# A change to a kernel

A Trainium2 kernel in raw Bass for eight cores. Each change is traced through the code before it is run; then its result is given, and at the end why.

## The inputs

From the reference program:

~~~python
kernel_name = 'mk_decoder_postln_d2_seqx_r8_5637a0'
~~~

The reference program's inputs, by name, type and shape, before any split over the cores:

~~~text
x: float32 [32, 64, 128]
ctx_1024: float32 [32, 64, 128]
mask_BxS2_bf1: bool [32, 64]
L0_attn_Wq: float32 [128, 128]
L0_attn_bq: float32 [128]
L0_attn_Wk: float32 [128, 128]
L0_attn_bk: float32 [128]
L0_attn_Wv: float32 [128, 128]
L0_attn_bv: float32 [128]
L0_xattn_Wq: float32 [128, 128]
L0_xattn_bq: float32 [128]
L0_xattn_Wk: float32 [128, 128]
L0_xattn_bk: float32 [128]
L0_xattn_Wv: float32 [128, 128]
L0_xattn_bv: float32 [128]
L0_xattn_Wo: float32 [128, 128]
L0_xattn_bo: float32 [128]
L0_ffn_Wq: float32 [128, 128]
L0_ffn_bq: float32 [128]
L0_ffn_Wk: float32 [128, 128]
L0_ffn_bk: float32 [128]
L0_ffn_Wv: float32 [128, 128]
L0_ffn_bv: float32 [128]
L0_ffn_Wo: float32 [128, 128]
L0_ffn_bo: float32 [128]
L0_ffn_Wg: float32 [128, 8]
L0_ffn_bg: float32 [8]
L0_ffn_W1: float32 [8, 128, 512]
L0_ffn_b1: float32 [8, 512]
L0_ffn_W2: float32 [8, 512, 128]
L0_ffn_b2: float32 [8, 128]
L1_attn_w_qkv: float32 [128, 384]
L1_attn_b_qkv: float32 [384]
L1_attn_w_out: float32 [128, 128]
L1_attn_b_out: float32 [128]
L1_xattn_Wq: float32 [128, 128]
L1_xattn_bq: float32 [128]
L1_xattn_Wk: float32 [128, 128]
L1_xattn_bk: float32 [128]
L1_xattn_Wv: float32 [128, 128]
L1_xattn_bv: float32 [128]
L1_xattn_Wo: float32 [128, 128]
L1_xattn_bo: float32 [128]
L1_xattn_g0: float32 [128]
L1_xattn_b0: float32 [128]
L1_xattn_g1: float32 [128]
L1_xattn_b1: float32 [128]
L1_ffn_router_w: float32 [8, 128]
L1_ffn_w_gate: float32 [8, 256, 128]
L1_ffn_w_up: float32 [8, 256, 128]
L1_ffn_w_down: float32 [8, 128, 256]
~~~

## The kernel

This version passes the check below. Parts that the changes do not touch are left out, as marked.

~~~python
from contextlib import ExitStack
import concourse.bass as bass
from concourse import mybir
F32 = mybir.dt.float32
F16 = mybir.dt.float16
BF16 = mybir.dt.bfloat16
U8 = mybir.dt.uint8
ALU = mybir.AluOpType
ACT = mybir.ActivationFunctionType
AX = mybir.AxisListType.X
P = 128
D = 128
SEQ = 64
BATCH = 32
CORES = 8
CORE_SEQS = BATCH // CORES
TOKENS = CORE_SEQS * SEQ
TILES = TOKENS // P
PAIR = P // SEQ
HEADS = 16
HD = D // HEADS
GROUPS = 4
GH = HEADS // GROUPS
HALF = HEADS // 2 * SEQ
VW = HD + 1
E = 8
D0 = 512 // P
F1 = 256 // P
INNER = (D0, F1)
BANK = 512
RING = 4
HIDDEN = 6
Y_RING = (2, 4)
BIASES, BIASED = 8, 3
GATING = {2: "max", 4: "gates", 5: "residuals"}
ROWS_AT = 12
LAG = 4
EPS = 1e-5
MHA_SCALE = float(HD) ** -0.5
ONE_SCALE = float(D) ** -0.5
ROPE_SCALE = 0.125
MASKED = -1e8
ATT = [["0q", "0k", "0v", "row 0v"],
# ... lines 44 to 47 left out
def att_width(name):
    return E if "gate" in name else D
W_OF = {}
W_PARTS = [0]
# ... lines 52 to 55 left out
        at += att_width(name)
    W_PARTS.append(at)
W_ATT = W_PARTS[-1]
W_UP0 = 0
W_DN0 = W_UP0 + E * D0 * D
W_GA1 = W_DN0 + E * D0 * D
W_UP1 = W_GA1 + E * F1 * D
W_DN1 = W_UP1 + E * F1 * D
W_MIX = W_DN1 + E * F1 * D
LOAD, PART = 2048, 512
COLS = ["0q", "0k", "0q partner", "0k partner", "m0k", "m2k", "m0q", "m1q", "m2q", "1q", "1k", "m1k", "m0v", "m1v"]
C_OF = {name: n for n, name in enumerate(COLS)}
C_B1 = len(COLS)
N_COLS = C_B1 + E * D0
K_ID, K_ROPE, K_BLOCK = 0, P, P + SEQ
K_SIGN = K_BLOCK + GH
K_IOTA = K_SIGN + 1
K_ROPE_Q = K_IOTA + E
N_CONST = K_ROPE_Q + SEQ
H_X, H_CONST = 0, TOKENS
H_COLS = H_CONST + N_CONST
N_HEAD = H_COLS + N_COLS
CLOCK = {"start": (14, 0), "x0T": (1, 1), "o0": (0, 1), "v2ctx": (1, 5), "xT": (1, 1), "m0.o": (0, 0),
         "m1.o": (0, 0), "m2.o": (0, 8), "oT": (2, 0), "m2.oT": (2, 2), "m0.w": (1, 5), "m1.w": (1, 5), "v1": (0, 3), "o1": (0, 1), "w1": (0, 1), "zT": (0, 1),
         "m2.w": (0, 4), "x6T": (1, 1), "y": (6, 4), "s": (0, 3), "sA": (0, 1)}
NORMS = [(0, "lb.a", 2), (1, "lb.stats", 1), (1, "lb.var", 1), (1, "lb.a", 2), (0, "lb", 1), (1, "lb", 2), (0, "l4.var", 1), (0, "l4.ve", 1), (1, "l4.ve", 1)]
class Signal:
    def __init__(self, sem, steps, inc=1):
        self.sem, self.steps, self.inc, self.given = sem, list(steps), inc, 0
        self.value = {x: (n + 1) * inc for n, x in enumerate(self.steps)}
        assert len(self.value) == len(self.steps)
    def after(self, step):
        return self.sem, self.value[step]
    def done(self, step):
        assert self.steps[self.given] == step, (self.steps[self.given], step)
        self.given += 1
        return self.sem, self.inc
def in_quarters(i, hb):
    return i == 1 and hb == 1
def by_head(i, hb):
    return i == 0 and hb == 0
def tensor_steps(i):
    first = ["x0T", "qk0", "v0", "ctxT", "s0", "kctx", "pT0", "o0", "v2ctx"]
    heads = {m: [f"m{m}.xT", f"m{m}.q"] + ["m1.k", "m1.v"] * (m == 1) + ["m2.qt"] * (m == 2) + [f"m{m}.sA"] + [f"m{m}.sB"] * by_head(i, 0) + [f"m{m}.s", f"m{m}.pT0"]
             + [f"m{m}.pT1a"] * in_quarters(i, 1) + [f"m{m}.pT1", f"m{m}.o", f"m{m}.oT", f"m{m}.w"] for m in range(3)}
    second = ["x2T", "qk1", "s1", "v1", "pT1", "o1", "w1", "zT", "g0", "gT", "gb"]
    return first + heads[0] + second + heads[1] + heads[2] + ["x6T", "g1", "y"]
def scalar_steps(i):
    first = ["x0T", "ctxT", "p0", "k2", "pT0"]
    heads = {m: [f"m{m}.xT", f"m{m}.q"] + ["m1.v"] * (m == 1) + [f"m{m}.p0"] + [f"m{m}.p1a"] * in_quarters(i, 1) + [f"m{m}.p1", f"m{m}.pt0"]
             + [f"m{m}.pt1b"] * in_quarters(i, 1) + [f"m{m}.oT"] for m in range(3)}
    norm = {n: [f"{n}.ln", f"{n}.rstd"] for n in ("l0", "l1", "l2", "l3")}
    second = ["x2T", "q1", "p1", "pT1", "o1", "z16", "zT", "g0", "gT"]
    return (first + norm["l0"] + heads[0] + norm["l1"] + second + norm["l2"] + heads[1] + norm["l3"] + heads[2]
            + ["gelu", "x16", "x6T"])
def vector_steps(i):
    def norm(n, pool=False, affine=False):
        return [f"{n}.stats", f"{n}.var"] + [f"{n}.ve"] * pool + [f"{n}.a"] * affine + [n]
    first = ["q0", "k0", "v0", "nm0"]
    if i:
        first += ["rec0", "k0ctx", "y0", "l0.stats", "l0.var", "vctx", "l0"]
    else:
        first += ["k0ctx", "vctx", "rec0", "y0", "l0.stats", "l0.var", "l0"]
    heads = {m: ["m1.kbd"] * (m == 1) + ["m2.qt"] * (m == 2) + [f"m{m}.mx0"] + [f"m{m}.sc0"] * (not by_head(i, 0)) + [f"m{m}.mx1"]
             + ([f"m{m}.sc1a", f"m{m}.sc1", f"m{m}.pt1a"] if in_quarters(i, 1) else [f"m{m}.sc1", f"m{m}.pt1"])
             + [f"m{m}.den", f"m{m}.o"] + ["m2.oq"] * (m == 2) for m in range(3)}
    second = ["k1", "nm1", "v1", "rec1", "xb", "z", "z16", "gnm", "grec", "gates0", "yx", "yb", "ye0"]
    return (first + ["v2ctx"] + heads[0] + norm("l1") + second + norm("l2") + heads[1] + norm("l3")
            + heads[2] + norm("la", True, True) + ["m2.shift", "m2.y"] + norm("lb", True, True) + norm("l4", True)
            + ["x16", "ye"] + norm("l5", True))
def pool_steps():
    return ["k0", "k2", "la", "lb", "l4", "l5"]
def build(nc, t):
    ctx = ExitStack()
    with ctx:
        def sb(name, shape, dt=F32):
            return ctx.enter_context(nc.sbuf_tensor(name, shape, dt))
        def sem(name):
            return ctx.enter_context(nc.semaphore(name))
        watt = sb("watt", [P, W_ATT])
        wmix32 = sb("wmix32", [P, W_MIX])
        wmix = sb("wmix", [P, 2, W_MIX], F16)
        head = sb("head", [P, N_HEAD])
        b2 = sb("b2", [E, D])
        rot = sb("rot", [P, 2 * D])
        first_row = sb("first_row", [P, P])
        first_row16 = sb("first_row16", [P, SEQ], BF16)
        eps = sb("eps", [P, 1])
        half = sb("half", [P, 1])
        qcol = sb("qcol", [P, 3])
        idle = sb("idle", [P, BANK], F16)
        kmask8 = sb("kmask8", [P, TOKENS], U8)
        kmask = sb("kmask", [P, TILES, P])
        ctx_low = sb("ctx_low", [P, TILES, P])
        seq_any = sb("seq_any", [P, TILES * PAIR])
        amask = sb("amask", [P, TILES, P], BF16)
        cs = sb("cs", [P, TILES, D])
        ys = sb("ys", [P, TILES, D])
        zs = sb("zs", [P, TILES, D])
        xT = sb("xT", [P, TILES, P])
        ctxT = sb("ctxT", [P, TILES, P])
        k0T = sb("k0T", [P, TILES, P])
        k2T = sb("k2T", [P, TILES, P])
        qT = sb("qT", [P, TILES, P])
        kT = sb("kT", [P, TILES, P])
        kbd = [sb(f"kbd{m}", [P, TILES, GH, P]) for m in range(3)]
        vpad = [sb(f"vpad{m}", [P, TILES, PAIR, HEADS // 2, 2, VW]) for m in range(3)]
        v1 = sb("v1", [SEQ, TILES, PAIR, D])
        probs = sb("probs", [P, TILES, 2, HALF])
        pt = sb("pt", [P, TILES, 2, HALF])
        p1 = sb("p1", [P, TILES, SEQ])
        p1T = sb("p1T", [SEQ, TILES, P])
        oT = sb("oT", [P, TILES, P])
        os_ = sb("os", [P, TILES, HEADS, HD])
        qt = sb("qt", [P, TILES, D])
        mx = sb("mx", [P, TILES, 2, HEADS // 2])
        rden = sb("rden", [P, TILES, HEADS])
        sm = sb("sm", [P, TILES, 4])
        stats = sb("stats", [P, TILES, 6])
        mv = sb("mv", [P, TILES, 2])
        ve = sb("ve", [P, TILES, 1])
        rstd = sb("rstd", [P, TILES, 1])
        ge = sb("ge", [P, TILES, E])
        gates = sb("gates", [P, 2, TILES, E])
# ... lines 180 to 185 left out
        pair = ctx.enter_context(nc.psum_tensor("bank_ac0", [P, 2, BANK], F32))
        banks = {x: [pair[:, "ac".index(x)] if x in "ac" and i == 0 else ctx.enter_context(nc.psum_tensor(f"bank_{x}{i}", [P, BANK], F32))[:]
# ... lines 188 to 203 left out
        act_did = [Signal(sem(f"scalar_did{i}"), scalar_steps(i)) for i in range(TILES)]
        dve_did = [Signal(sem(f"vector_did{i}"), vector_steps(i)) for i in range(TILES)]
# ... lines 206 to 223 left out
        def h32_after(c):
            return (h32_by_vector if c in h32_by_vector.value else h32_by_scalar).after(c)
        def column(f, n):
            return n if f else n // D0 * D0 + (0, 2, 1, 3)[n % D0]
        def used_after(c):
            f, n = c
            return h_used.after(c) if c in h_used.value else y_full.after((f, n // INNER[f]))
        def lockstep(chain):
            live = [chain(i) for i in range(TILES)]
            while live:
                live = [c for c in live if next(c, "ended") != "ended"]
        xs = head[:, H_X:H_X + TOKENS].rearrange("p (t d) -> p t d", t=TILES)
        kc = head[:, H_CONST:H_CONST + N_CONST]
        cols = head[:, H_COLS:H_COLS + N_COLS]
        def weight(name):
            return watt[:, W_OF[name]:W_OF[name] + att_width(name)]
        def parity(ap, u):
            return ap.rearrange("p (j u i) -> p u j i", u=2, i=HD)[:, u]
        def row(name):
            return weight("row " + name)
        def col(name):
            return cols[:, C_OF[name]:C_OF[name] + 1]
        def at_bank(x, i, a=0, n=P):
            return banks[x][i][:, a:a + n]
        def scores(i, hb):
            return banks["ab"[hb]][i][:].rearrange("p (h k) -> p h k", k=SEQ)
        def first_scores():
            return pair[:, :, 0:HALF // 2].rearrange("p two (h k) -> p two h k", k=SEQ)
        def attended(i):
            return at_bank("b", i, 0, HEADS * VW).rearrange("p (h w) -> p h w", h=HEADS)
        def up_bank(n):
            return banks["ab"[n % 2]][n % RING // 2]
        def y_bank(f, e):
            n = e % Y_RING[f]
            return banks["x"][n][:, 0:TOKENS] if n < 2 else banks["c"][n - 2][:, TOKENS:2 * TOKENS]
        def last_y(i):
            return at_bank("ca"[i], 1 - i, (2 * P, 0)[i])
        def by_seq(ap):
            return ap.rearrange("p (s k) -> p s k", s=PAIR)
        def blocks(ap):
            return ap.unsqueeze(1).broadcast_to([P, GH, P])
        block_mask = kc[:, K_BLOCK:K_BLOCK + GH].unsqueeze(2).broadcast_to([P, GH, P])
        @block.sync
        def _(sp):
# ... lines 268 to 279 left out
            for i in range(TILES):
                sp.wait_ge(*dve_did[i].after("l5"))
                sp.dma_start(t["out"][i * P:(i + 1) * P], xs[:, i]).then_inc(stored, 16)
            sp.wait_ge(stored, 16 * TILES)
        @block.tensor
        def _(pe):
            mm = nc.tensor.matmul
            def transpose(out, src, n=P):
                return nc.tensor.transpose(out, src, kc[0:n, K_ID:K_ID + n])
            def prod3(out, left, right, first=True, last=True, check=False):
                mm(out, left(0), right(0), start=first, stop=False, skip_group_check=check)
                mm(out, left(0), right(1), start=False, stop=False, skip_group_check=check)
                return mm(out, left(1), right(0), start=False, stop=last, skip_group_check=check)
            def keep_clock(step, i, x="a"):
                for _ in range(CLOCK[step][i]):
                    mm(banks[x][i][:], idle[:, 0:P], idle[:], start=True, stop=True)
            def project(out, name, src):
                return mm(out, weight(name), src, start=True, stop=True)
            def with_bias(out, name):
                mm(out, first_row[:], row(name), start=True, stop=False)
            def project_tokens(out, src, name):
                return mm(out, src, weight(name), start=True, stop=True)
            def values_of(out, name, src):
                for b in range(PAIR):
                    for u in range(2):
                        last = mm(out[64 * u:64 * u + 64, b * 64:(b + 1) * 64], src[:, b * SEQ:(b + 1) * SEQ], parity(weight(name), u),
                                  start=True, stop=True)
                return last
# ... lines 308 to 345 left out
            def context_of(i):
                pe.wait_ge(*act_did[i].after("ctxT"))
                pe.wait_ge(watt_in[1], 16)
                project(at_bank("b", i, P), "m0k", ctxT[:, i])
                values_of(at_bank("b", i, 2 * P), "m0v", ctxT[:, i])
                project(at_bank("c", i, P), "m2k", ctxT[:, i]).then_inc(*pe_did[i].done("kctx"))
            def places(i):
                pe.wait_ge(*dve_did[i].after("v0"))
                pe.wait_ge(*act_did[i].after("p0"))
                transpose(at_bank("a", i, 2 * P)[0:SEQ], p1[:, i]).then_inc(*pe_did[i].done("pT0"))
            def attend0(i):
                pe.wait_ge(*act_did[i].after("pT0"))
                for b in range(PAIR):
                    at = slice(b * SEQ, (b + 1) * SEQ)
                    last = mm(at_bank("x", i)[at], p1T[:, i, at], v1[:, i, b], start=True, stop=True)
                last.then_inc(*pe_did[i].done("o0"))
                keep_clock("o0", i)
            def values2(i):
                pe.wait_ge(*act_did[i].after("k2"))
                values_of(at_bank("c", i, 2 * P), "m2v", k2T[:, i]).then_inc(*pe_did[i].done("v2ctx"))
                keep_clock("v2ctx", i)
            def single1(i):
                pe.wait_ge(*act_did[i].after("x2T"))
                project(at_bank("x", i, P), "1q", xT[:, i])
                project(at_bank("c", i), "1k", xT[:, i]).then_inc(*pe_did[i].done("qk1"))
                yield
                pe.wait_ge(*act_did[i].after("q1"))
                pe.wait_ge(*dve_did[i].after("k1"))
                for b in range(PAIR):
                    at = slice(b * SEQ, (b + 1) * SEQ)
                    last = mm(at_bank("x", i, 3 * P, SEQ)[at], qT[:, i, at], kT[:, i, at], start=True, stop=True)
                last.then_inc(*pe_did[i].done("s1"))
                yield
                for b in range(PAIR):
                    last = mm(at_bank("b", i, b * D)[0:SEQ], xT[:, i, b * SEQ:(b + 1) * SEQ], weight("1v"), start=True, stop=True)
                last.then_inc(*pe_did[i].done("v1"))
                keep_clock("v1", i)
                yield
                pe.wait_ge(*act_did[i].after("p1"))
                transpose(at_bank("a", i, 2 * P)[0:SEQ], p1[:, i]).then_inc(*pe_did[i].done("pT1"))
                yield
                pe.wait_ge(*act_did[i].after("pT1"))
                pe.wait_ge(*dve_did[i].after("v1"))
                for b in range(PAIR):
                    at = slice(b * SEQ, (b + 1) * SEQ)
                    last = mm(at_bank("x", i)[:, at], v1[:, i, b], p1T[:, i, at], start=True, stop=True)
                last.then_inc(*pe_did[i].done("o1"))
                keep_clock("o1", i)
                yield
                pe.wait_ge(*act_did[i].after("o1"))
                project_tokens(at_bank("c", i), oT[:, i], "1o").then_inc(*pe_did[i].done("w1"))
                keep_clock("w1", i)
                yield
            def open_scores(i, x, heads):
                for b in range(PAIR):
                    at = slice(b * SEQ, (b + 1) * SEQ)
                    mm(at_bank(x, i, 0, heads * SEQ)[at], first_row16[:], amask[:, i, at].unsqueeze(1).broadcast_to([P, heads, SEQ]),
                       start=True, stop=False, skip_group_check=True)
            def mha(i, m, normed):
                pe.wait_ge(*dve_did[i].after(normed))
                transpose(at_bank("x", i), xs[:, i]).then_inc(*pe_did[i].done(f"m{m}.xT"))
                if m == 0:
                    pe.wait_ge(masked, 4)
                    pe.wait_ge(*dve_did[i].after("vctx"))
                    if i == 0:
                        open_scores(i, "a", 4)
# ... lines 412 to 422 left out
                def score(g, x, at_col):
                    rows = slice(32 * g, 32 * g + 32)
                    for b in range(PAIR):
                        at = slice(b * SEQ, (b + 1) * SEQ)
                        last = mm(at_bank(x, i, at_col, 256)[at], qT[rows, i, at], kbd[m][rows, i, :, at],
                                  start=m > 0, stop=m > 0 or at_col > 0 or (by_head(i, 0) and g < 2), skip_group_check=m == 0)
                    return last
                pe.wait_ge(*act_did[i].after(f"m{m}.q"))
                if by_head(i, 0):
                    if m == 1:
                        values_of(at_bank("x", i, 3 * P), "m1v", xT[:, i]).then_inc(*pe_did[i].done("m1.v"))
                    if m == 0:
                        pe.wait_ge(*dve_did[i].after("v2ctx"))
                        open_scores(i, "c", 4)
                        pe.wait_ge(*dve_did[1].after("vctx"))
                        open_scores(1, "a", 8)
                    if m == 2:
# ... lines 440 to 469 left out
                def transposed(hb):
                    pe.wait_ge(*act_did[i].after(f"m{m}.p{hb}a" if in_quarters(i, hb) else f"m{m}.p{hb}"))
                    for j in range(4):
                        if in_quarters(i, hb) and j == 2:
                            pe.wait_ge(*act_did[i].after(f"m{m}.p1"))
                        last = transpose(at_bank("c", 0, j * P) if in_quarters(i, hb) and j > 1 else at_bank("ca"[hb], i, j * P),
                                         probs[:, i, hb, j * P:(j + 1) * P])
                        if in_quarters(i, hb) and j == 1:
                            last.then_inc(*pe_did[i].done(f"m{m}.pT1a"))
                    last.then_inc(*pe_did[i].done(f"m{m}.pT{hb}"))
# ... lines 480 to 515 left out
            def before_mixture0(i):
# ... lines 517 to 519 left out
                pe.wait_ge(head_in, 16)
                transpose(at_bank("x", i), xs[:, i]).then_inc(*pe_did[i].done("x0T"))
                keep_clock("x0T", i)
                pe.wait_ge(watt_in[0], 16)
# ... lines 524 to 526 left out
                pe.wait_ge(watt_in[2], 16)
                yield from mha(i, 0, "l0")
                pe.wait_ge(*dve_did[i].after("l1"))
                transpose(at_bank("x", i), xs[:, i]).then_inc(*pe_did[i].done("x2T"))
                keep_clock("xT", i)
                yield
# ... lines 533 to 537 left out
            def gate_scores0(i):
                pe.wait_ge(*act_did[i].after("zT"))
                with_bias(at_bank("c", i, P, E), "gate")
                mm(at_bank("c", i, P, E), xT[:, i], weight("gate 0"), start=False, stop=True).then_inc(*pe_did[i].done("g0"))
                yield
            def gate_biases(i):
                pe.wait_ge(*dve_did[i].after("gates0"))
                transpose(at_bank("c", i, 3 * P)[0:E], gates[:, 0, i]).then_inc(*pe_did[i].done("gT"))
                yield
            def add_gate_biases(i):
                pe.wait_ge(*act_did[i].after("gT"))
                pe.wait_ge(b2_in, 16)
                mm(at_bank("c", i), gatesT[:, i], b2[:], start=True, stop=True).then_inc(*pe_did[i].done("gb"))
                yield
            def before_mixture1(i):
# ... lines 553 to 560 left out
                pe.wait_ge(*dve_did[i].after("l4"))
                transpose(at_bank("x", i), xs[:, i]).then_inc(*pe_did[i].done("x6T"))
                keep_clock("x6T", i)
                yield
            def gate_scores1(i):
                pe.wait_ge(*act_did[i].after("x6T"))
                mm(at_bank("c", i, P, E), xT[:, i], weight("gate 1"), start=True, stop=True).then_inc(*pe_did[i].done("g1"))
                yield
            def mixture(f):
# ... lines 570 to 573 left out
                for n in range(total + LAG):
                    if n == 1:
                        lockstep(gate_scores1 if f else gate_scores0)
                    if n < total:
                        if n >= RING:
                            pe.wait_ge(*h32_after((f, n - RING)))
                        ups = (W_GA1, W_UP1) if f else (W_UP0,)
                        for k, first in enumerate(ups):
                            at = first + column(f, n) * D
                            pe.wait_ge(*wmix_lo.after(at // PART))
                            last = prod3(up_bank(n)[:, k * TOKENS:(k + 1) * TOKENS], lambda h: wmix[:, h, at:at + D], lambda h: x16[:, f, h])
# ... lines 585 to 589 left out
                    if n >= LAG and (f, (n - LAG) // inner) != by_tile:
# ... lines 591 to 602 left out
                        for i in range(TILES):
                            own = slice(i * P, (i + 1) * P)
                            if (f, c) in lo_done.value:
                                last = prod3(y_bank(f, e)[:, own], lambda h: h16[:, c % HIDDEN, h, own], lambda h: wmix[:, h, at:at + D],
                                             first=opens and i == 0, last=closes, check=True)
                            else:
                                last = mm(y_bank(f, e)[:, own], h32[:, c % HIDDEN, own], wmix32[:, at:at + D], start=opens and i == 0, stop=closes,
# ... lines 610 to 617 left out
            def last_expert(i):
                f, e = by_tile
                if i == 0:
                    pe.wait_ge(*y_read.after((f, e - Y_RING[f])))
                own = slice(i * P, (i + 1) * P)
                for c in range(e * F1, (e + 1) * F1):
                    at = W_DN1 + c * D
                    pe.wait_ge(wmix32_in[at // LOAD], 16)
                    pe.wait_ge(*h32_after((f, c)))
                    last = mm(last_y(i), h32[:, c % HIDDEN, own], wmix32[:, at:at + D], start=c % F1 == 0, stop=c % F1 == F1 - 1)
                last.then_inc(*pe_did[i].done("y"))
                yield
# ... lines 630 to 635 left out
        def _(act):
            go = nc.scalar.activation
            def copied(i, step, dst, src):
                act.wait_ge(*pe_did[i].after(step))
                go(dst, src, ACT.Copy).then_inc(*act_did[i].done(step))
            def norm(i, name):
                act.wait_ge(*dve_did[i].after(f"{name}.var"))
                go(ve[:, i], mv[:, i, 1:2], ACT.Ln, bias=eps[:]).then_inc(*act_did[i].done(f"{name}.ln"))
                act.wait_ge(*act_did[i].after(f"{name}.ln"))
                go(rstd[:, i], ve[:, i], ACT.Exp, scale=-0.5).then_inc(*act_did[i].done(f"{name}.rstd"))
                yield
            def softmax(i, a):
                act.wait_ge(*dve_did[i].after(f"nm{a}"))
                go(p1[:, i], at_bank("x", i, 3 * P, SEQ), ACT.Exp, bias=sm[:, i, 1:2],
                   accum_out=sm[:, i, 2:3]).then_inc(*act_did[i].done(f"p{a}"))
                yield
                if a == 0:
                    act.wait_ge(*pe_did[i].after("kctx"))
                    go(k2T[:, i], at_bank("c", i, P), ACT.Identity, bias=col("m2k")).then_inc(*act_did[i].done("k2"))
                copied(i, f"pT{a}", p1T[:, i], at_bank("a", i, 2 * P)[0:SEQ])
                yield
            def mha(i, m):
                copied(i, f"m{m}.xT", xT[:, i], at_bank("x", i))
                yield
                act.wait_ge(*pe_did[i].after(f"m{m}.q"))
                act.wait_ge(rotated, 3)
                go(qT[:, i], at_bank("x", i, P), ACT.Identity, bias=qcol[:, m:m + 1], scale=MHA_SCALE).then_inc(*act_did[i].done(f"m{m}.q"))
                yield
                if m == 1:
                    act.wait_ge(*pe_did[i].after("m1.v"))
                    for u in range(2):
                        at = slice(64 * u, 64 * u + 64)
                        last = go(vpad[1][at, i, :, :, u, 0:HD], at_bank("x", i, 3 * P)[at].rearrange("p (b j d) -> p b j d", b=PAIR, d=HD), ACT.Copy)
                    last.then_inc(*act_did[i].done("m1.v"))
                    yield
                def exp(hb):
                    if by_head(i, hb):
                        act.wait_ge(*dve_did[i].after(f"m{m}.mx{hb}"))
                        for h in range(HEADS // 2):
                            last = go(probs[:, i, hb, h * SEQ:(h + 1) * SEQ], first_scores()[:, h // 4, h % 4], ACT.Exp, bias=mx[:, i, hb, h:h + 1])
                    elif in_quarters(i, hb):
                        act.wait_ge(*dve_did[i].after(f"m{m}.sc{hb}a"))
                        go(probs[:, i, hb, 0:256], probs[:, i, hb, 0:256], ACT.Exp).then_inc(*act_did[i].done(f"m{m}.p{hb}a"))
                        act.wait_ge(*dve_did[i].after(f"m{m}.sc{hb}"))
                        last = go(probs[:, i, hb, 256:512], probs[:, i, hb, 256:512], ACT.Exp)
                    else:
                        act.wait_ge(*dve_did[i].after(f"m{m}.sc{hb}"))
                        last = go(probs[:, i, hb], probs[:, i, hb], ACT.Exp)
                    last.then_inc(*act_did[i].done(f"m{m}.p{hb}"))
                exp(0)
                if i == 0:
                    exp(1)
                yield
                if i:
                    exp(1)
                act.wait_ge(*pe_did[i].after(f"m{m}.pT0"))
                go(pt[:, i, 0], banks["c"][i][:], ACT.Copy).then_inc(*act_did[i].done(f"m{m}.pt0"))
                if in_quarters(i, 1):
                    act.wait_ge(*pe_did[i].after(f"m{m}.pT1"))
                    go(pt[:, i, 1, 256:512], banks["c"][0][:, 256:512], ACT.Copy).then_inc(*act_did[i].done(f"m{m}.pt1b"))
                if m == 2 and i == TILES - 1:
                    nc.scalar.preload_act_table_set("gelu_and_others")
                yield
                if m < 2:
                    act.wait_ge(*pe_did[i].after(f"m{m}.oT"))
                    go(oT[:, i], at_bank("c", i), ACT.Identity, bias=col(f"m{m}v")).then_inc(*act_did[i].done(f"m{m}.oT"))
                    yield
                else:
                    copied(i, f"m{m}.oT", oT[:, i], at_bank("c", i))
            def before_mixture0(i):
# ... lines 706 to 710 left out
                act.wait_ge(filled, 3)
                yield from norm(i, "l0")
                yield from mha(i, 0)
                yield from norm(i, "l1")
# ... lines 715 to 729 left out
            def gate_exp(i):
                act.wait_ge(*dve_did[i].after("gnm"))
                go(ge[:, i], at_bank("c", i, P, E), ACT.Exp, bias=sm[:, i, 1:2], accum_out=sm[:, i, 2:3]).then_inc(*act_did[i].done("g0"))
                yield
            def gate_biases(i):
                copied(i, "gT", gatesT[:, i], at_bank("c", i, 3 * P)[0:E])
                yield
# ... lines 737 to 769 left out
            def split_hi(n):
                act.wait_ge(wmix32_in[n * PART // LOAD], 16)
                at = slice(n * PART, (n + 1) * PART)
                go(wmix[:, 0, at], wmix32[:, at], ACT.Copy).then_inc(*hi_by_scalar.done(n))
            def mixture1():
                for n in range(E * F1):
                    c = (1, n)
                    act.wait_ge(*up_full.after(c))
                    if n >= HIDDEN:
                        act.wait_ge(*used_after((1, n - HIDDEN)))
                    go(h32[:, n % HIDDEN], up_bank(n)[:, 0:TOKENS], ACT.Silu).then_inc(*silu_done.done(c))
                    if n == 4:
                        act.wait_ge(*gate_link.after(12))
                        go(gw[:, 2:4], gw[:, 0:2], ACT.Tanh, scale=0.5).then_inc(gate_tanh, 1)
            def weights(n):
                at = slice(W_PARTS[n], W_PARTS[n + 1])
                act.dma_start(watt[:, at], t["watt"][:, at]).then_inc(watt_in[n], 16)
# ... lines 787 to 796 left out
        def _(dve):
            v = nc.vector
            tt, stt = v.tensor_tensor, v.scalar_tensor_tensor
            def norm_stats(i, name, src):
                v.bn_stats(stats[:, i], src).then_inc(*dve_did[i].done(f"{name}.stats"))
                dve.wait_ge(*dve_did[i].after(f"{name}.stats"))
                v.bn_aggr(mv[:, i], stats[:, i]).then_inc(*dve_did[i].done(f"{name}.var"))
            def norm(i, name, src, pool=False, gain=None, shift=None, dst=None):
                dst = xs[:, i] if dst is None else dst
                norm_stats(i, name, src)
                if pool:
                    dve.wait_ge(*dve_did[i].after(f"{name}.var"))
                    v.tensor_scalar(ve[:, i], mv[:, i, 1:2], EPS, None, ALU.add).then_inc(*dve_did[i].done(f"{name}.ve"))
                if gain is not None:
                    dve.wait_ge(*dve_did[i].after(f"{name}.var"))
                    stt(zs[:, i], src, mv[:, i, 0:1], gain, ALU.subtract, ALU.mult).then_inc(*dve_did[i].done(f"{name}.a"))
                yield
                dve.wait_ge(*(pool_did[i].after(name) if pool else act_did[i].after(f"{name}.rstd")))
                if gain is None:
                    last = v.tensor_scalar(dst, src, mv[:, i, 0:1], rstd[:, i], ALU.subtract, ALU.mult)
                else:
                    dve.wait_ge(*dve_did[i].after(f"{name}.a"))
                    last = stt(dst, zs[:, i], rstd[:, i], shift, ALU.mult, ALU.add)
                last.then_inc(*dve_did[i].done(name))
                yield
            def place_values(i, m, src, step):
                for u in range(2):
                    at = slice(64 * u, 64 * u + 64)
                    last = v.tensor_copy(vpad[m][at, i, :, :, u, 0:HD], src[at].rearrange("p (b j d) -> p b j d", b=PAIR, d=HD))
                last.then_inc(*dve_did[i].done(step))
            def single0(i):
                dve.wait_ge(*pe_did[i].after("qk0"))
                for n, (x, dst) in enumerate((("q", qT), ("k", kT))):
                    rope = kc[:, (K_ROPE_Q, K_ROPE)[n]:(K_ROPE_Q, K_ROPE)[n] + SEQ].unsqueeze(1).broadcast_to([P, PAIR, SEQ])
                    stt(by_seq(dst[:, i]), by_seq(at_bank("xc"[n], i, (P, 0)[n])), col(f"0{x}"), rope, ALU.add, ALU.mult).then_inc(*dve_did[i].done(f"{x}0"))
                dve.wait_ge(*pe_did[i].after("v0"))
                add_row(i, "a", 0)
# ... lines 834 to 836 left out
                if i == 0:
                    keys_of_context(i)
                    values_of_context(i)
                yield
            def single1(i):
                dve.wait_ge(*pe_did[i].after("qk1"))
                v.tensor_scalar(kT[:, i], at_bank("c", i), col("1k"), None, ALU.add).then_inc(*dve_did[i].done("k1"))
                yield
                row_max(i, 1)
                yield
                dve.wait_ge(*pe_did[i].after("v1"))
                add_row(i, "b", 1)
                yield
                one_over_sum(i, 1)
                tt(zs[:, i], xs[:, i], row("1o"), ALU.add).then_inc(*dve_did[i].done("xb"))
                yield
            def add_row(i, x, a):
                tt(v1[:, i], at_bank(x, i, 0, PAIR * D)[0:SEQ].rearrange("p (b d) -> p b d", b=PAIR), row(f"{a}v")[0:SEQ].unsqueeze(1).broadcast_to([SEQ, PAIR, D]),
                   ALU.add).then_inc(*dve_did[i].done(f"v{a}"))
            def row_max(i, a):
                dve.wait_ge(*pe_did[i].after(f"s{a}"))
                v.reduce_max(sm[:, i, 1:2], at_bank("x", i, 3 * P, SEQ), AX, negate=True).then_inc(*dve_did[i].done(f"nm{a}"))
            def one_over_sum(i, a):
                dve.wait_ge(*act_did[i].after(f"p{a}"))
                v.reciprocal(sm[:, i, 3:4], sm[:, i, 2:3]).then_inc(*dve_did[i].done(f"rec{a}"))
                dve.wait_ge(*dve_did[i].after(f"rec{a}"))
            def mask():
                seqs = (lambda ap: ap.rearrange("p t (s k) -> p (t s) k", s=PAIR))
                dve.wait_ge(mask_in, 16)
                v.tensor_copy(kmask[:].rearrange("p t k -> p (t k)"), kmask8[:]).then_inc(masked, 1)
                dve.wait_ge(masked, 1)
                v.reduce_max(seq_any[:], seqs(kmask[:]), AX).then_inc(masked, 1)
                dve.wait_ge(masked, 2)
                tt(seqs(ctx_low[:]), seqs(kmask[:]), seq_any[:].unsqueeze(2).broadcast_to([P, TILES * PAIR, SEQ]), ALU.subtract).then_inc(masked, 1)
                dve.wait_ge(masked, 3)
                v.tensor_scalar(amask[:], ctx_low[:], -MASKED, None, ALU.mult).then_inc(masked, 1)
            def keys_of_context(i):
                dve.wait_ge(masked, 4)
                dve.wait_ge(*pe_did[i].after("kctx"))
                stt(k0T[:, i], at_bank("b", i, P), col("m0k"), kmask[:, i], ALU.add, ALU.mult).then_inc(*dve_did[i].done("k0ctx"))
            def values_of_context(i):
                dve.wait_ge(filled, 3)
                dve.wait_ge(*pe_did[i].after("kctx"))
                place_values(i, 0, at_bank("b", i, 2 * P), "vctx")
            def mha(i, m):
                if m == 1:
                    dve.wait_ge(*pe_did[i].after("m1.k"))
                    stt(kbd[1][:, i], blocks(at_bank("c", i)), col("m1k"), block_mask, ALU.add, ALU.mult).then_inc(*dve_did[i].done("m1.kbd"))
                if m == 2:
                    dve.wait_ge(*pe_did[i].after("m2.qt"))
                    dve.wait_ge(rotated, 4)
                    tt(qt[:, i], at_bank("c", i), row("m2q"), ALU.add).then_inc(*dve_did[i].done("m2.qt"))
                yield
                def shifted(hb, h0, h1):
                    at = slice(h0, h1)
                    return tt(probs[:, i, hb].rearrange("p (h k) -> p h k", k=SEQ)[:, at], scores(i, hb)[:, at],
                              mx[:, i, hb, at].unsqueeze(2).broadcast_to([P, h1 - h0, SEQ]), ALU.add)
                for hb in range(2):
                    if by_head(i, hb):
                        dve.wait_ge(*pe_did[i].after(f"m{m}.sA"))
                        v.reduce_max(mx[:, i, hb].rearrange("p (two h) -> p two h", two=2), first_scores(), AX,
                                     negate=True).then_inc(*dve_did[i].done(f"m{m}.mx{hb}"))
                        continue
                    dve.wait_ge(*pe_did[i].after(f"m{m}.s"))
                    v.reduce_max(mx[:, i, hb], scores(i, hb), AX, negate=True).then_inc(*dve_did[i].done(f"m{m}.mx{hb}"))
                    dve.wait_ge(*dve_did[i].after(f"m{m}.mx{hb}"))
                    if in_quarters(i, hb):
                        shifted(hb, 0, 4).then_inc(*dve_did[i].done(f"m{m}.sc{hb}a"))
                        shifted(hb, 4, 8).then_inc(*dve_did[i].done(f"m{m}.sc{hb}"))
                    else:
                        shifted(hb, 0, 8).then_inc(*dve_did[i].done(f"m{m}.sc{hb}"))
                yield
                if in_quarters(i, 1):
                    dve.wait_ge(*pe_did[i].after(f"m{m}.pT1a"))
                    v.tensor_copy(pt[:, i, 1, 0:256], at_bank("a", i, 0, 256)).then_inc(*dve_did[i].done(f"m{m}.pt1a"))
                else:
                    dve.wait_ge(*pe_did[i].after(f"m{m}.pT1"))
                    v.tensor_copy(pt[:, i, 1], banks["a"][i][:]).then_inc(*dve_did[i].done(f"m{m}.pt1"))
                yield
                if m == 2 and i:
                    yield
                dve.wait_ge(*pe_did[i].after(f"m{m}.o"))
                v.reciprocal(rden[:, i], attended(i)[:, :, HD]).then_inc(*dve_did[i].done(f"m{m}.den"))
                dve.wait_ge(*dve_did[i].after(f"m{m}.den"))
                tt(os_[:, i], attended(i)[:, :, 0:HD], rden[:, i].unsqueeze(2).broadcast_to([P, HEADS, HD]), ALU.mult).then_inc(*dve_did[i].done(f"m{m}.o"))
                yield
            def residual(i, m, name):
                dve.wait_ge(*pe_did[i].after(f"m{m}.w"))
                yield from norm(i, name, at_bank("x", i, 2 * P))
            def before_mixture0(i):
                yield from single0(i)
                one_over_sum(i, 0)
                if i:
                    keys_of_context(i)
                dve.wait_ge(*pe_did[i].after("o0"))
                stt(at_bank("x", i, 2 * P), at_bank("x", i), sm[:, i, 3:4], xs[:, i], ALU.mult, ALU.add).then_inc(*dve_did[i].done("y0"))
                dve.wait_ge(*dve_did[i].after("y0"))
                norm_stats(i, "l0", at_bank("x", i, 2 * P))
                yield
                if i:
                    values_of_context(i)
                dve.wait_ge(*act_did[i].after("l0.rstd"))
                v.tensor_scalar(xs[:, i], at_bank("x", i, 2 * P), mv[:, i, 0:1], rstd[:, i], ALU.subtract, ALU.mult).then_inc(*dve_did[i].done("l0"))
                yield
                dve.wait_ge(*pe_did[i].after("v2ctx"))
                place_values(i, 2, at_bank("c", i, 2 * P), "v2ctx")
                yield from mha(i, 0)
                yield from residual(i, 0, "l1")
                yield from single1(i)
                dve.wait_ge(*pe_did[i].after("w1"))
                dve.wait_ge(*dve_did[i].after("xb"))
                stt(zs[:, i], at_bank("c", i), sm[:, i, 3:4], zs[:, i], ALU.mult, ALU.add).then_inc(*dve_did[i].done("z"))
                yield
                dve.wait_ge(*act_did[i].after("z16"))
                at = slice(i * P, (i + 1) * P)
                tt(x16[:, 0, 1, at], at_bank("x", i), x16[:, 0, 0, at], ALU.subtract).then_inc(*dve_did[i].done("z16"))
                yield
            def gate_max(i):
                dve.wait_ge(*pe_did[i].after("g0"))
                v.reduce_max(sm[:, i, 1:2], at_bank("c", i, P, E), AX, negate=True).then_inc(*dve_did[i].done("gnm"))
                yield
            def gates0(i):
                dve.wait_ge(*act_did[i].after("g0"))
                v.reciprocal(sm[:, i, 3:4], sm[:, i, 2:3]).then_inc(*dve_did[i].done("grec"))
                dve.wait_ge(*dve_did[i].after("grec"))
                v.tensor_scalar(gates[:, 0, i], ge[:, i], sm[:, i, 3:4], None, ALU.mult).then_inc(*dve_did[i].done("gates0"))
                yield
            def residuals(i):
                tt(ys[:, i], zs[:, i], xs[:, i], ALU.add).then_inc(*dve_did[i].done("yx"))
                yield
            def add_biases(i):
                dve.wait_ge(*pe_did[i].after("gb"))
                dve.wait_ge(*y_read.after((0, BIASED - 1)))
                tt(ys[:, i], ys[:, i], at_bank("c", i), ALU.add).then_inc(*dve_did[i].done("yb"))
                yield
            def weigh(f, e):
                dve.wait_ge(*y_full.after((f, e)))
                if e == 0:
                    if f == 0:
                        for i in range(TILES):
                            dve.wait_ge(*dve_did[i].after("yx"))
                    else:
                        dve.wait_ge(*gate_link.after(21))
                else:
                    dve.wait_ge(*y_read.after((f, e - 1)))
                    if f == 0 and e == BIASED:
                        for i in range(TILES):
                            dve.wait_ge(*dve_did[i].after("yb"))
                for i in range(TILES):
                    src = xs if f and e == 0 else ys
                    last = stt(ys[:, i], y_bank(f, e)[:, i * P:(i + 1) * P], gates[:, f, i, e:e + 1], src[:, i], ALU.mult, ALU.add)
                last.then_inc(*y_read.done((f, e)))
            def mixture0():
                inner = D0
                for n in range(E * D0 + LAG):
                    c = (0, n)
                    if n in GATING:
                        lockstep({"max": gate_max, "gates": gates0, "residuals": residuals}[GATING[n]])
                    if c in h32_by_vector.value:
                        bias = cols[:, C_B1 + column(0, n):C_B1 + column(0, n) + 1]
                        dve.wait_ge(*hi_done.after(c))
                        if n >= HIDDEN:
                            dve.wait_ge(*used_after((0, n - HIDDEN)))
                        v.tensor_scalar(h32[:, n % HIDDEN], up_bank(n)[:, 0:TOKENS], bias, 0.0, ALU.add, ALU.max).then_inc(*h32_by_vector.done(c))
                    if n == ROWS_AT:
                        dve.wait_ge(watt_in[3], 16)
                        tt(row("m2q"), row("m2q"), row("m2v"), ALU.add).then_inc(rotated, 1)
# ... lines 1004 to 1007 left out
            def gates1():
# ... lines 1009 to 1012 left out
                def spread(ap):
                    return ap.unsqueeze(2).broadcast_to([P, TILES, E])
                def first_of(vals, top, c, onehot, n):
                    tt(onehot, vals, spread(top), ALU.is_equal).then_inc(*gate_link.done(n))
                    dve.wait_ge(*gate_link.after(n))
                    stt(tmp, onehot, -float(E), iota, ALU.mult, ALU.add).then_inc(*gate_link.done(n + 1))
                    dve.wait_ge(*gate_link.after(n + 1))
                    yield
                    v.tensor_reduce(c, tmp, AX, ALU.min).then_inc(*gate_link.done(n + 2))
                    dve.wait_ge(*gate_link.after(n + 2))
                    tt(onehot, tmp, spread(c), ALU.is_equal).then_inc(*gate_link.done(n + 3))
                    dve.wait_ge(*gate_link.after(n + 3))
                    yield
# ... lines 1026 to 1030 left out
                v.reduce_max(m1, lg, AX)
                stt(ab, lg, -1.0, lg, ALU.mult, ALU.max).then_inc(*gate_link.done(1))
                dve.wait_ge(*gate_link.after(1))
                yield
                yield from first_of(lg, m1, c1, one1, 2)
                tt(t1, lg, spread(m1), ALU.subtract)
                stt(masked, one1, -1e30, lg, ALU.mult, ALU.add).then_inc(*gate_link.done(6))
                dve.wait_ge(*gate_link.after(6))
                v.reduce_max(m2, masked, AX)
# ... lines 1040 to 1042 left out
                yield from first_of(masked, m2, c2, one2, 8)
                tt(t2, masked, spread(m2), ALU.subtract)
                tt(k2, ab, spread(m2), ALU.max).then_inc(*gate_link.done(12))
                dve.wait_ge(*gate_link.after(12))
                stt(k1, k1, -0.02, t1, ALU.mult, ALU.is_le)
                stt(k2, k2, -0.02, t2, ALU.mult, ALU.is_le).then_inc(*gate_link.done(13))
                dve.wait_ge(*gate_link.after(13))
                yield
                dve.wait_ge(gate_tanh, 1)
                v.tensor_scalar(gw[:, 10:12], tanhs, -1.0, 1.0, ALU.mult, ALU.add)
                v.tensor_scalar(tanhs, tanhs, 1.0, None, ALU.add).then_inc(*gate_link.done(14))
                dve.wait_ge(*gate_link.after(14))
                yield
                v.reciprocal(gw[:, 10:12], gw[:, 10:12])
                tt(kept, kept, tanhs, ALU.mult).then_inc(*gate_link.done(15))
                dve.wait_ge(*gate_link.after(15))
                yield
                tt(kept, kept, gw[:, 10:12], ALU.mult).then_inc(*gate_link.done(16))
                dve.wait_ge(*gate_link.after(16))
                yield
# ... lines 1063 to 1067 left out
                yield
                tt(one1, one1, spread(r1), ALU.mult).then_inc(*gate_link.done(19))
                tt(one2, one2, spread(r2), ALU.mult).then_inc(*gate_link.done(20))
                dve.wait_ge(*gate_link.after(20))
                tt(gates[:, 1], one1, one2, ALU.add).then_inc(*gate_link.done(21))
                yield
            def mixture1():
# ... lines 1075 to 1078 left out
                for n in range(E * F1 + LAG):
                    if n < E * F1:
                        c = (1, n)
                        dve.wait_ge(*silu_done.after(c))
                        tt(h32[:, n % HIDDEN], up_bank(n)[:, TOKENS:2 * TOKENS], h32[:, n % HIDDEN], ALU.mult).then_inc(*h32_by_vector.done(c))
                    for _ in range({0: 1, 1: 1, 2: 1, 3: 1, 5: 1, 6: 2, 7: 2, 8: 2}.get(n, 0)):
                        next(gating, None)
                    for e in {9: (0, 1), 10: (2,), 11: (3,), 13: (4,), 15: (5,), 17: (6,)}.get(n, ()):
                        weigh(1, e)
            def before_mixture1(i):
                dve.wait_ge(*y_full.after((0, E - 1)))
                dve.wait_ge(*y_read.after((0, E - 2)))
                stt(at_bank("c", i, 2 * P), y_bank(0, E - 1)[:, i * P:(i + 1) * P], gates[:, 0, i, E - 1:E], ys[:, i],
                    ALU.mult, ALU.add).then_inc(*dve_did[i].done("ye0"))
                dve.wait_ge(*dve_did[i].after("ye0"))
                yield from norm(i, "l2", at_bank("c", i, 2 * P))
# ... lines 1095 to 1102 left out
                if i == 0:
                    yield
                tt(cs[:, i], xs[:, i], row("b1"), ALU.add).then_inc(*dve_did[i].done("m2.shift"))
                dve.wait_ge(*act_did[i].after("gelu"))
                tt(ys[:, i], ys[:, i], zs[:, i], ALU.add).then_inc(*dve_did[i].done("m2.y"))
# ... lines 1108 to 1112 left out
                at = slice(i * P, (i + 1) * P)
                tt(x16[:, 1, 1, at], at_bank("x", i), x16[:, 1, 0, at], ALU.subtract).then_inc(*dve_did[i].done("x16"))
                yield
            def leave(i):
                f, e = by_tile
                dve.wait_ge(*pe_did[i].after("y"))
                dve.wait_ge(*y_read.after((f, e - 1)))
                stt(ys[:, i], last_y(i), gates[:, f, i, e:e + 1], ys[:, i], ALU.mult, ALU.add).then_inc(*dve_did[i].done("ye"))
                dve.wait_ge(*dve_did[i].after("ye"))
                yield from norm(i, "l5", ys[:, i], pool=True)
# ... lines 1123 to 1126 left out
            old, new = (ap.rearrange("p (c two) -> p two c", two=2) for ap in (watt[:, 0:2 * D], rot[:]))
            tt(new[:, 0], old[:, 0], old[:, 1], ALU.subtract)
            tt(new[:, 1], old[:, 1], old[:, 0], ALU.add).then_inc(rotated, 1)
            stt(cols[:, at:at + 2], cols[:, partner:partner + 2], kc[:, K_SIGN:K_SIGN + 1], cols[:, at:at + 2], ALU.mult, ALU.add).then_inc(rotated, 1)
            v.tensor_scalar(qcol[:], cols[:, C_OF["m0q"]:C_OF["m0q"] + 3], MHA_SCALE, None, ALU.mult)
            v.tensor_scalar(col("1q"), col("1q"), ONE_SCALE, None, ALU.mult).then_inc(rotated, 1)
            dve.wait_ge(rotated, 3)
            mask()
# ... lines 1135 to 1140 left out
        def _(pool):
            g = nc.gpsimd
            def columns_of(n):
                return slice(n * PART, n * PART + (PART // 2 if W_DN0 // PART <= n < W_GA1 // PART else PART))
            def split_hi(n):
                pool.wait_ge(wmix32_in[n * PART // LOAD], 16)
                at = columns_of(n)
                g.tensor_copy(wmix[:, 0, at], wmix32[:, at]).then_inc(*hi_by_pool.done(n))
            def split_lo(n):
                at = columns_of(n)
                pool.wait_ge(*(hi_by_pool if n in hi_by_pool.value else hi_by_scalar).after(n))
                g.tensor_tensor(wmix[:, 1, at], wmix32[:, at], wmix[:, 0, at], ALU.subtract).then_inc(*wmix_lo.done(n))
            def key_blocks(i, m):
                pool.wait_ge(*(act_did[i].after("k2") if m else dve_did[i].after("k0ctx")))
                g.tensor_tensor(kbd[m][:, i], blocks((k2T if m else k0T)[:, i]), block_mask, ALU.mult).then_inc(*pool_did[i].done(f"k{m}"))
            def power(i, name):
                pool.wait_ge(*dve_did[i].after(f"{name}.ve"))
                g.tensor_tensor(rstd[:, i], ve[:, i], half[:], ALU.pow).then_inc(*pool_did[i].done(name))
            def lo(f, n):
                c = (f, n)
                pool.wait_ge(*hi_done.after(c))
                pool.wait_ge(*h32_after(c))
                g.tensor_tensor(h16[:, n % HIDDEN, 1], h32[:, n % HIDDEN], h16[:, n % HIDDEN, 0], ALU.subtract).then_inc(*lo_done.done(c))
            for m in range(3):
                g.memset(vpad[m][:].rearrange("p t b j u w -> p (t b j u w)"), 0.0)
# ... lines 1166 to 1227 left out
    def att(name):
        return np.broadcast_to(bias[name[4:]][None], (P, att_width(name))) if name.startswith("row ") else proj[name]
# ... lines 1230 to 1252 left out
    def by_tile(a):
        return a.reshape(TILES, P, D).transpose(1, 0, 2).reshape(P, TOKENS)
# ... lines 1255 to 1260 left out
def kernel(**inputs):
    import numpy as np
    import concourse.bacc as bacc
    from concourse.bass_utils import run_bass_kernel_spmd
    nc = bacc.Bacc("TRN2", target_bir_lowering=False, num_devices=CORES)
    cores = [{"in_" + name: np.ascontiguousarray(a) for name, a in core.items()} for core in _arrays(inputs)]
    t = {name[3:]: nc.dram_tensor(name, a.shape, mybir.dt.from_np(a.dtype), kind="ExternalInput").ap() for name, a in cores[0].items()}
    t["out"] = nc.dram_tensor("out", (TOKENS, D), F32, kind="ExternalOutput").ap()
    build(nc, t)
    r = run_bass_kernel_spmd(nc, cores, core_ids=list(range(CORES)))
    return np.concatenate([core["out"].reshape(CORE_SEQS, SEQ, D) for core in r.results], axis=0)
~~~

## The check

Each version is built for the chip and then run in the instruction-level simulator with its race detector on. The run must end, and the outputs must be finite and agree with the reference within bounds. A version can fail by a data race, a semaphore race, a deadlock, NaN or inf, wrong values, a read of memory that it has not written, or a refusal by the build. The simulator fills memory that was never written with NaN and refuses most reads of bytes that still belong to an earlier tile. The race detector takes semaphore waits and drains, with what follows from them, as order. Queue order serves between TensorE's matmuls and transposes, except in the row-tile case below; on another engine it does not order a compute instruction's write after an earlier compute instruction's read, whatever the distance. It also counts as data races, when nothing orders them, two engines on one PSUM bank and 32-partition quadrant, reads included; two matmuls from different row tiles of one tiling mode into one bank and quadrant; and two Pool instructions in which different Q7 cores both read or both write the same 16 partitions, the cores being counted from each operand's start partition. A wait on an engine's compute instruction covers its earlier compute instructions. Most reads of SBUF or PSUM bytes last written under another tensor's name are refused, padding included.

## Change 1, to the kernel above

~~~diff
--- before.py
+++ after.py
@@ -113,7 +113,7 @@
         return [f"{n}.stats", f"{n}.var"] + [f"{n}.ve"] * pool + [f"{n}.a"] * affine + [n]
     first = ["q0", "k0", "v0", "nm0"]
     if i:
-        first += ["rec0", "k0ctx", "y0", "l0.stats", "l0.var", "vctx", "l0"]
+        first += ["rec0", "k0ctx", "y0", "l0.stats", "l0.var", "l0", "vctx"]
     else:
         first += ["k0ctx", "vctx", "rec0", "y0", "l0.stats", "l0.var", "l0"]
     heads = {m: ["m1.kbd"] * (m == 1) + ["m2.qt"] * (m == 2) + [f"m{m}.mx0"] + [f"m{m}.sc0"] * (not by_head(i, 0)) + [f"m{m}.mx1"]
@@ -928,18 +928,21 @@
                 one_over_sum(i, 0)
                 if i:
                     keys_of_context(i)
+                    yield
                 dve.wait_ge(*pe_did[i].after("o0"))
                 stt(at_bank("x", i, 2 * P), at_bank("x", i), sm[:, i, 3:4], xs[:, i], ALU.mult, ALU.add).then_inc(*dve_did[i].done("y0"))
                 dve.wait_ge(*dve_did[i].after("y0"))
                 norm_stats(i, "l0", at_bank("x", i, 2 * P))
                 yield
+                dve.wait_ge(*act_did[i].after("l0.rstd"))
+                v.tensor_scalar(xs[:, i], at_bank("x", i, 2 * P), mv[:, i, 0:1], rstd[:, i], ALU.subtract, ALU.mult).then_inc(*dve_did[i].done("l0"))
+                yield
                 if i:
                     values_of_context(i)
-                dve.wait_ge(*act_did[i].after("l0.rstd"))
-                v.tensor_scalar(xs[:, i], at_bank("x", i, 2 * P), mv[:, i, 0:1], rstd[:, i], ALU.subtract, ALU.mult).then_inc(*dve_did[i].done("l0"))
-                yield
                 dve.wait_ge(*pe_did[i].after("v2ctx"))
                 place_values(i, 2, at_bank("c", i, 2 * P), "v2ctx")
+                if i == 0:
+                    yield
                 yield from mha(i, 0)
                 yield from residual(i, 0, "l1")
                 yield from single1(i)
~~~

### Trace

1. Hunks.
 - Hunk 1, `vector_steps(1)`: "vctx" moves behind "l0". Only the values of `dve_did[1]` for those two change.
 - Hunk 2a, chain 1: a `yield` after `keys_of_context(1)`, so y0(1) and its statistics (bank x1, `sm`, `stats`, `mv`) move a round later.
 - Hunk 2b: the l0 write of `xs[:, i]` now comes before `values_of_context(1)` (reads b1, writes `vpad[0]`), with a `yield` between.
 - Hunk 2c, chain 0: a `yield` after the v2ctx placement (reads c0, writes `vpad[2]`).

2. Do the steps match the issue order? `done` asserts the order. Chain 1 issues rec0, k0ctx, y0, l0.stats, l0.var, l0, vctx, v2ctx, which is the new list followed by "v2ctx". Chain 0 keeps k0ctx, vctx, rec0, y0, l0.stats, l0.var, l0, v2ctx. The assertion holds, and `after` recomputes the values.

3. Rounds of the VectorE `lockstep`, counted after the last yield of `single0` (partly left out, unchanged).
 - Round A: chain 0 rec0, y0, statistics; chain 1 rec0, k0ctx.
 - Round B: chain 0 l0; chain 1 y0, statistics.
 - Round C: chain 0 v2ctx; chain 1 l0.
 - Round D: chain 0 enters `mha` and yields with nothing issued; chain 1 issues vctx, v2ctx, enters `mha` and yields.
 - Round E: chain 0 waits for m0.sA; chain 1 waits for m0.s.
 Both chains gained one yield, so later rounds keep their pairing.

4. Can the new order deadlock at PE's cross-chain wait? In chain 0 PE runs `pe.wait_ge(*dve_did[1].after("vctx"))` before `open_scores(1, "a", 8)`, before its by-head scores are complete. VectorE's first wait on such a score is round E. vctx(1) is issued in round D and waits only for `filled` 3 and kctx(1), both earlier. Without the yield of hunk 2c, mx0(0) would have come in round D ahead of vctx(1); that yield closes the question.

5. Can l0 deadlock?
 - l0(0) waits for ACT's l0.rstd(0), which needs l0.var(0) of round A. ACT takes norm(0) before norm(1), so it does not need l0.var(1) first.
 - y0(1) in round B waits for o0(1), which depends on `act_did[1].after("pT0")`, produced before the norms. PE lines 524-526 are left out; l0(0), the first wait of `mha(0)`, no longer sits behind y0(1), so PE reaching that wait cannot be held by o0(1).
 - v2ctx(0) in round C waits for PE `values2(0)`, which needs ACT's k2(0) and, being part of the context preparation, is not gated by any l0 in the printed code. l0(1) follows it, and waits for rstd(1) from the statistics of round B.
 - PE `mha(1)` waits for l0(1), then vctx(1): the same order as the new VectorE order. No cycle is found.

6. Which waits lost cover? Formerly l0(1) covered vctx(1). Does a waiter of l0(1) touch bank b1 or `vpad[0]`? PE `mha` uses l0(1) only for `transpose(at_bank("x", i), xs[:, i])`, bank x1. For m == 0 it then waits on vctx(i) explicitly before opening scores. Lines 412-422 are left out, but they follow that wait. So b1 is still read by VectorE before PE reuses it.

7. l0(0) formerly covered y0(1) and the statistics of chain 1. After l0(0), PE's chain 0 writes bank x0, and its `open_scores(0, "a", 4)` writes a0; x1 is reached by PE again at the transpose of `mha(1)`, after l0(1). l0(1) comes later in VectorE's stream than y0(1) and bn_stats, so its wait covers them. No bank collision on x1.

8. v2ctx(0) formerly covered vctx(1) and l0(1). PE waits on it and opens c0, then has a separate wait for vctx(1) before a1. vctx(1) also follows l0(1) now, so that wait covers more. For c1, v2ctx(1) reads after `pe_did[1].after("v2ctx")`; the next c1 writes visible are probability transposes behind p0(1), hence behind sc0(1), issued after v2ctx(1). Ordered.

9. Data on VectorE itself. `one_over_sum(1)` ends with its own wait on rec0, so `sm[:, 1, 3:4]` is landed before y0(1), a round later. `dve.wait_ge(*dve_did[i].after("y0"))` stands before the statistics and covers the read of `xs` that l0 overwrites. l0 reads `mv` and `rstd` behind rstd's increment, which ACT gave after waiting for l0.var. `stats`, `mv`, `rstd` are sliced by i, so interleaving chains do not share bytes. `vpad[0]` still waits for `filled` 3, so the copy lands after the memsets; its PE readers follow the explicit vctx wait. No numbers change, only order.

10. Weighing. No operand or buffer is new and no wait was removed. The riskiest access is the later b1 read in vctx(1), with PE reusing that bank; PE's wait on vctx closes it. The riskiest cycle, PE's chain 0 on vctx(1), is closed by the added yield of chain 0. The forecast is a pass; the remaining doubt is the left-out PE lines.

Verdict before the run: it passes the check (chance of passing: 90 in 100).

### Result

The version passed the check. It also gave the right result on a Trainium2 chip.

## Why change 1 passed

A near version deadlocked:

~~~text
DeadlockException: Deadlock detected!
simulate(): machine quiescent with 61 timeline(s) still parked — deadlock:
  core 0 I-1299: parked on SemWait { wait: SyncWait { sync_type: semaphore, id: 124, ant_name: Some("tensor_did1"), wait_mode: sem_ge_imm, wait_value: Some(18), wait_reg: None }, receive_overhead_ns: 8 }
  core 0 I-1709: parked on SemWait { wait: SyncWait { sync_type: semaphore, id: 123, ant_name: Some("tensor_did0"), wait_mode: sem_ge_imm, wait_value: Some(19), wait_reg: None }, receive_overhead_ns: 7 }
[cut]
~~~

From that version to this one:

~~~diff
--- before.py
+++ after.py
@@ -937,9 +937,11 @@
                 dve.wait_ge(*act_did[i].after("l0.rstd"))
                 v.tensor_scalar(xs[:, i], at_bank("x", i, 2 * P), mv[:, i, 0:1], rstd[:, i], ALU.subtract, ALU.mult).then_inc(*dve_did[i].done("l0"))
+                yield
                 if i:
                     values_of_context(i)
-                yield
                 dve.wait_ge(*pe_did[i].after("v2ctx"))
                 place_values(i, 2, at_bank("c", i, 2 * P), "v2ctx")
+                if i == 0:
+                    yield
                 yield from mha(i, 0)
                 yield from residual(i, 0, "l1")
~~~

The case turns on lockstep pairing, a rule from the code: `live = [c for c in live if next(c, "ended") != "ended"]` runs chain 0 before chain 1 in each round, and VectorE meets its waits in that order.

Chain 1 gains a `yield` after `keys_of_context(i)`. The near version gave chain 0 none, so chain 1 trailed it by a round. Chain 0 then reached `dve.wait_ge(*pe_did[i].after(f"m{m}.w"))` with m = 0 ahead of chain 1's `m0.o`.

The message fits. In `tensor_steps(0)`, m0.w is step 19: `tensor_did0` ≥ 19 is chain 0's residual wait. In `tensor_steps(1)`, without sB but with pT1a, m0.oT is step 18: `tensor_did1` ≥ 18 is likely ScalarE's `m0.oT` wait. TensorE's oT(1) needs VectorE's m0.o(1), queued behind the wait for w(0). w(0) likely stands behind oT(1) on TensorE, whose lines are partly left out.

Chain 0's added `if i == 0:` / `yield` puts both m0.o steps in one round and w(0) in the next. Up to these waits the printed lines of the original kernel gave both chains equal yield counts. Moving `values_of_context` behind the yield leaves the count unchanged.

The trace in hindsight. Step 3 decided it: "Both chains gained one yield, so later rounds keep their pairing" is right on recount.

Step 10 ranks as the riskiest cycle "PE's chain 0 on vctx(1)". The near version shows another: it issued vctx(1) in round C, ahead of chain 0's m0.mx0 in round D, and parked at m0.w(0) and m0.oT(1). The trace never followed the rounds that far. The cycle in step 4, vctx(1) after the moved yield with chain 0's own yield missing, is not run.

Steps 5, 6 and 8 rested partly on left-out TensorE lines. The pass settles their doubts for the simulator, and the chip gave the right result.

To carry over. When a yield is added to one of two chains run in lockstep on an engine, count the yields of both chains up to each later wait that needs the other chain's work through another engine, not only up to the moved instructions.
